# Group-pipeline rescheduling in the fused layer pair: diagonals read from the product banks, earlier kernel coefficients, and delayed square additions on GpSimd

A Trainium2 kernel in raw Bass, reviewed for correctness before it was run.

## The reference

~~~python
import numpy as np
import jax
import jax.numpy as jnp
def _softmax(x, axis=-1):
    return jax.nn.softmax(x, axis=axis)
def _gelu(x):
    return jax.nn.gelu(x, approximate=True)
def _silu(x):
    return jax.nn.silu(x)
def _sigmoid(x):
    return jax.nn.sigmoid(x)
def _layernorm(x, axis=-1, eps=1e-05):
    m = jnp.mean(x, axis=axis, keepdims=True)
    v = jnp.var(x, axis=axis, keepdims=True)
    return (x - m) / jnp.sqrt(v + eps)
def _scatter_add(tgt, idx, src, axis=0):
    return tgt.at[idx].add(src)
def _segment_sum(src, seg, n):
    return jax.ops.segment_sum(src, seg, n)
kernel_name = 'mk_adj_resnorm_d4_adj_r2_d67095'
def setup_inputs(seed: int=0):
    np.random.seed(seed)
    _w = jnp.asarray
    def _rec_inputs():
        import jax
        import jax.numpy as jnp
        _gk = jax.random.key(seed)
        x = 7.22e-05 + 1 * jax.random.normal(jax.random.fold_in(_gk, 1), (64, 128, 512), jnp.float32)
        _a = jax.random.bernoulli(jax.random.fold_in(_gk, 2), 0.03125, (128, 128))
        _a = jnp.logical_or(_a, jnp.swapaxes(_a, -1, -2))
        _a = jnp.logical_or(_a, jnp.eye(128, dtype=bool))
        _af = _a.astype(jnp.float32)
        _af = _af * jax.random.uniform(jax.random.fold_in(_gk, 3), (128, 128), jnp.float32, 0.05, 0.108252)
        adj = _af
        return (x, adj)
    x, adj = _rec_inputs()
    def _L0_gnn_setup():
        import jax, jax.numpy as jnp
        import numpy as np
        def _ada_gcn(xn, weight, bias):
            N, B, L = xn.shape
            x_norm = xn / jnp.maximum(jnp.linalg.norm(xn, axis=-1, keepdims=True), 1e-12)
            mean_sim = jnp.einsum('nbl,mbl->nm', x_norm, x_norm) / B
            k = max(int(N * 0.3), 1)
            _, idx = jax.lax.top_k(mean_sim, k + 1)
            rows = jnp.arange(N)[:, None]
            non_self = idx != rows
            order = jnp.cumsum(non_self.astype(jnp.int32), axis=1) - 1
            keep = non_self & (order < k)
            mask = jnp.zeros((N, N), dtype=bool).at[jnp.broadcast_to(rows, idx.shape), idx].set(keep)
            A = jnp.where(mask, mean_sim, jnp.zeros((), mean_sim.dtype))
            deg = A.sum(axis=0)
            dinv = jnp.where(deg > 0, jax.lax.rsqrt(deg), jnp.zeros((), deg.dtype))
            An = dinv[:, None] * A * dinv[None, :]
            xw = jnp.einsum('nbl,lo->nbo', xn, weight)
            out = jnp.einsum('sd,sbl->dbl', An, xw) + bias
            return out
        key = jax.random.key(seed)
        k1, k2 = jax.random.split(key)
        B, L, N = (32, 128, 512)
        x = jax.random.normal(k1, (B, L, N), dtype=jnp.float32)
        limit = float(np.sqrt(6.0 / (L + L)))
        weight = jax.random.uniform(k2, (L, L), dtype=jnp.float32, minval=-limit, maxval=limit)
        bias = jnp.zeros((L,), dtype=jnp.float32)
        return {'x': x, 'weight': weight, 'bias': bias}
    _L0_gnn_all = _L0_gnn_setup()
    _L0_gnn_in = {k: v for k, v in _L0_gnn_all.items() if k in ('bias',)}
    del _L0_gnn_all
    def _L1_gnn_setup():
        import jax, jax.numpy as jnp
        import numpy as np
        EPS = 1e-08
        def _row_stochastic_causal(A, causal_mask):
            A = A * causal_mask
            deg = jnp.maximum(A.sum(axis=-1, keepdims=True), EPS)
            return A / deg
        key = jax.random.key(seed)
        k = jax.random.split(key, 5)
        B, N, D = (4, 1024, 512)
        s = 1.0 / np.sqrt(D)
        h = jax.random.normal(k[0], (B, N, D), dtype=jnp.float32)
        W_lang = jax.random.normal(k[1], (D, D), dtype=jnp.float32) * s
        W_grav = jax.random.normal(k[2], (D, D), dtype=jnp.float32) * s
        W_V = jax.random.normal(k[3], (D, D), dtype=jnp.float32) * s
        W_O = jax.random.normal(k[4], (D, D), dtype=jnp.float32) * s
        causal_mask = jnp.tril(jnp.ones((N, N), dtype=jnp.float32))
        gate_logit = jnp.zeros((), jnp.float32)
        log_sigma = jnp.zeros((), jnp.float32)
        return {'h': h, 'causal_mask': causal_mask, 'W_lang': W_lang, 'W_grav': W_grav, 'W_V': W_V, 'W_O': W_O, 'gate_logit': gate_logit, 'log_sigma': log_sigma}
    _L1_gnn_all = _L1_gnn_setup()
    _L1_gnn_in = {k: v for k, v in _L1_gnn_all.items() if k in ('W_lang', 'W_grav', 'W_V', 'W_O', 'gate_logit', 'log_sigma')}
    del _L1_gnn_all
    def _L2_gnn_setup():
        import jax, jax.numpy as jnp
        import numpy as np
        def _ada_gcn(xn, weight, bias):
            N, B, L = xn.shape
            x_norm = xn / jnp.maximum(jnp.linalg.norm(xn, axis=-1, keepdims=True), 1e-12)
            mean_sim = jnp.einsum('nbl,mbl->nm', x_norm, x_norm) / B
            k = max(int(N * 0.3), 1)
            _, idx = jax.lax.top_k(mean_sim, k + 1)
            rows = jnp.arange(N)[:, None]
            non_self = idx != rows
            order = jnp.cumsum(non_self.astype(jnp.int32), axis=1) - 1
            keep = non_self & (order < k)
            mask = jnp.zeros((N, N), dtype=bool).at[jnp.broadcast_to(rows, idx.shape), idx].set(keep)
            A = jnp.where(mask, mean_sim, jnp.zeros((), mean_sim.dtype))
            deg = A.sum(axis=0)
            dinv = jnp.where(deg > 0, jax.lax.rsqrt(deg), jnp.zeros((), deg.dtype))
            An = dinv[:, None] * A * dinv[None, :]
            xw = jnp.einsum('nbl,lo->nbo', xn, weight)
            out = jnp.einsum('sd,sbl->dbl', An, xw) + bias
            return out
        key = jax.random.key(seed)
        k1, k2 = jax.random.split(key)
        B, L, N = (32, 128, 512)
        x = jax.random.normal(k1, (B, L, N), dtype=jnp.float32)
        limit = float(np.sqrt(6.0 / (L + L)))
        weight = jax.random.uniform(k2, (L, L), dtype=jnp.float32, minval=-limit, maxval=limit)
        bias = jnp.zeros((L,), dtype=jnp.float32)
        return {'x': x, 'weight': weight, 'bias': bias}
    _L2_gnn_all = _L2_gnn_setup()
    _L2_gnn_in = {k: v for k, v in _L2_gnn_all.items() if k in ('bias',)}
    del _L2_gnn_all
    def _L3_gnn_setup():
        import jax, jax.numpy as jnp
        import numpy as np
        DIM = 199
        K_HOP = 3
        def _khop_support(n, k):
            A = np.eye(n, dtype=np.float64)
            idx = np.arange(n)
            A[idx, (idx + 1) % n] = 1.0
            A[(idx + 1) % n, idx] = 1.0
            S = np.linalg.matrix_power(A, k)
            return (S > 0).astype(np.float32)
        key = jax.random.key(seed)
        kx, kk = jax.random.split(key)
        batch, n, f = (128, DIM, 512)
        x = jax.random.normal(kx, (batch, n, f), dtype=jnp.float32)
        support = jnp.asarray(_khop_support(n, K_HOP))
        limit = float(np.sqrt(6.0 / (n + n)))
        kernel = jax.random.uniform(kk, (n, n), minval=-limit, maxval=limit, dtype=jnp.float32)
        bias = jnp.zeros((f,), dtype=jnp.float32)
        return {'x': x, 'support': support, 'kernel': kernel, 'bias': bias}
    _L3_gnn_all = _L3_gnn_setup()
    _L3_gnn_in = {k: v for k, v in _L3_gnn_all.items() if k in ('bias',)}
    del _L3_gnn_all
    return {'x': x, 'adj': adj, 'L0_gnn_bias': _L0_gnn_in['bias'], 'L1_gnn_W_lang': _L1_gnn_in['W_lang'], 'L1_gnn_W_grav': _L1_gnn_in['W_grav'], 'L1_gnn_W_V': _L1_gnn_in['W_V'], 'L1_gnn_W_O': _L1_gnn_in['W_O'], 'L1_gnn_gate_logit': _L1_gnn_in['gate_logit'], 'L1_gnn_log_sigma': _L1_gnn_in['log_sigma'], 'L2_gnn_bias': _L2_gnn_in['bias'], 'L3_gnn_bias': _L3_gnn_in['bias']}
def reference(x, adj, L0_gnn_bias, L1_gnn_W_lang, L1_gnn_W_grav, L1_gnn_W_V, L1_gnn_W_O, L1_gnn_gate_logit, L1_gnn_log_sigma, L2_gnn_bias, L3_gnn_bias):
    import jax
    import jax.numpy as jnp
    def _L0_gnn_ref(x, weight, bias):
        import jax, jax.numpy as jnp
        import numpy as np
        def _ada_gcn(xn, weight, bias):
            N, B, L = xn.shape
            x_norm = xn / jnp.maximum(jnp.linalg.norm(xn, axis=-1, keepdims=True), 1e-12)
            mean_sim = jnp.einsum('nbl,mbl->nm', x_norm, x_norm) / B
            k = max(int(N * 0.3), 1)
            _, idx = jax.lax.top_k(mean_sim, k + 1)
            rows = jnp.arange(N)[:, None]
            non_self = idx != rows
            order = jnp.cumsum(non_self.astype(jnp.int32), axis=1) - 1
            keep = non_self & (order < k)
            mask = jnp.zeros((N, N), dtype=bool).at[jnp.broadcast_to(rows, idx.shape), idx].set(keep)
            A = jnp.where(mask, mean_sim, jnp.zeros((), mean_sim.dtype))
            deg = A.sum(axis=0)
            dinv = jnp.where(deg > 0, jax.lax.rsqrt(deg), jnp.zeros((), deg.dtype))
            An = dinv[:, None] * A * dinv[None, :]
            xw = jnp.einsum('nbl,lo->nbo', xn, weight)
            out = jnp.einsum('sd,sbl->dbl', An, xw) + bias
            return out
        xn = jnp.transpose(x, (2, 0, 1))
        num_levels = 1
        for _ in range(num_levels):
            xn = _ada_gcn(xn, weight, bias)
        return jnp.transpose(xn, (1, 2, 0))
    def _L1_gnn_ref(h, causal_mask, W_lang, W_grav, W_V, W_O, gate_logit, log_sigma):
        import jax, jax.numpy as jnp
        import numpy as np
        EPS = 1e-08
        def _row_stochastic_causal(A, causal_mask):
            A = A * causal_mask
            deg = jnp.maximum(A.sum(axis=-1, keepdims=True), EPS)
            return A / deg
        z_l = jnp.einsum('bnd,ed->bne', h, W_lang)
        z_g = jnp.einsum('bnd,ed->bne', h, W_grav)
        v = jnp.einsum('bnd,ed->bne', h, W_V)
        N = h.shape[-2]
        not_eye = 1.0 - jnp.eye(N, dtype=h.dtype)
        zn = z_l / jnp.maximum(jnp.linalg.norm(z_l, axis=-1, keepdims=True), EPS)
        A_l = jnp.maximum(jnp.einsum('bnd,bmd->bnm', zn, zn), 0.0) * not_eye
        sq = jnp.sum(z_g * z_g, axis=-1, keepdims=True)
        d2 = jnp.maximum(sq + jnp.swapaxes(sq, -1, -2) - 2.0 * jnp.einsum('bnd,bmd->bnm', z_g, z_g), 0.0)
        sigma = jnp.exp(log_sigma)
        A_g = jnp.exp(-d2 / (2.0 * sigma * sigma)) * not_eye
        K_l = _row_stochastic_causal(A_l, causal_mask)
        K_g = _row_stochastic_causal(A_g, causal_mask)
        w_l = jax.nn.sigmoid(gate_logit)
        K = w_l * K_l + (1.0 - w_l) * K_g
        out = jnp.einsum('bnm,bmd->bnd', K, v)
        return jnp.einsum('bnd,ed->bne', out, W_O)
    def _L2_gnn_ref(x, weight, bias):
        import jax, jax.numpy as jnp
        import numpy as np
        def _ada_gcn(xn, weight, bias):
            N, B, L = xn.shape
            x_norm = xn / jnp.maximum(jnp.linalg.norm(xn, axis=-1, keepdims=True), 1e-12)
            mean_sim = jnp.einsum('nbl,mbl->nm', x_norm, x_norm) / B
            k = max(int(N * 0.3), 1)
            _, idx = jax.lax.top_k(mean_sim, k + 1)
            rows = jnp.arange(N)[:, None]
            non_self = idx != rows
            order = jnp.cumsum(non_self.astype(jnp.int32), axis=1) - 1
            keep = non_self & (order < k)
            mask = jnp.zeros((N, N), dtype=bool).at[jnp.broadcast_to(rows, idx.shape), idx].set(keep)
            A = jnp.where(mask, mean_sim, jnp.zeros((), mean_sim.dtype))
            deg = A.sum(axis=0)
            dinv = jnp.where(deg > 0, jax.lax.rsqrt(deg), jnp.zeros((), deg.dtype))
            An = dinv[:, None] * A * dinv[None, :]
            xw = jnp.einsum('nbl,lo->nbo', xn, weight)
            out = jnp.einsum('sd,sbl->dbl', An, xw) + bias
            return out
        xn = jnp.transpose(x, (2, 0, 1))
        num_levels = 1
        for _ in range(num_levels):
            xn = _ada_gcn(xn, weight, bias)
        return jnp.transpose(xn, (1, 2, 0))
    def _L3_gnn_ref(x, support, kernel, bias):
        import jax, jax.numpy as jnp
        import numpy as np
        DIM = 199
        K_HOP = 3
        def _khop_support(n, k):
            A = np.eye(n, dtype=np.float64)
            idx = np.arange(n)
            A[idx, (idx + 1) % n] = 1.0
            A[(idx + 1) % n, idx] = 1.0
            S = np.linalg.matrix_power(A, k)
            return (S > 0).astype(np.float32)
        W = support * kernel
        out = jnp.einsum('bnf,nm->bmf', x, W)
        out = out + bias
        return out
    x = _layernorm(x + _L0_gnn_ref(x, adj, L0_gnn_bias), axis=-1)
    x = _layernorm(x + _L1_gnn_ref(x, adj, L1_gnn_W_lang, L1_gnn_W_grav, L1_gnn_W_V, L1_gnn_W_O, L1_gnn_gate_logit, L1_gnn_log_sigma), axis=-1)
    x = _layernorm(x + _L2_gnn_ref(x, adj, L2_gnn_bias), axis=-1)
    x = _layernorm(x + _L3_gnn_ref(x, adj, adj, L3_gnn_bias), axis=-1)
    return x
_drawn_inputs = setup_inputs
def setup_inputs(seed=0):
    import zlib
    import numpy as np
    out = dict(_drawn_inputs(seed))
    spreads = {'L0_gnn_bias': (0.0, 0.1), 'L2_gnn_bias': (0.0, 0.1), 'L3_gnn_bias': (0.0, 0.1)}
    factors = {}
    for name, (base, spread) in spreads.items():
        noise = np.random.default_rng([zlib.crc32(name.encode()), seed]).standard_normal(out[name].shape)
        drawn = base * np.exp(spread * noise) if base else spread * noise
        out[name] = jnp.asarray(drawn.astype(out[name].dtype))
    for name, factor in factors.items():
        out[name] = (out[name] * factor).astype(out[name].dtype)
    return out
~~~

## The kernel before

This version passed the check below.

Parts that the change does not touch are left out, as marked.

~~~python
from contextlib import ExitStack
from itertools import count
import numpy as np
import concourse.bass as bass
from concourse import mybir
F32 = mybir.dt.float32
F32R = mybir.dt.float32r
ALU = mybir.AluOpType
ACT = mybir.ActivationFunctionType
AX = mybir.AxisListType
P = 128
N = 512
CH = N // P
GRP = 4
SGRP = 8
TOP = max(int(N * 0.3), 1)
LN_EPS = 1e-5
NORM_EPS = 1e-12
EPS = 1e-8
NEVER = -2.0 ** 126
CHOSEN = -2.0 ** 127
TRI = [0, 512, 896, 1152]
TRI_W = 1280
HALF = P // 2
RING = 32
SQ = 6
AN, U, WOV, AFTER_WEIGHTS = 0, 8, 18, 26
AFTER_RING = AFTER_WEIGHTS + RING
STAGE, PARTS, NORMED, SPARE, WORK, EXTRA, SLOTS = 64, 72, 76, 80, 84, 89, 97
SERIAL = count()
# ... lines 31 to 34 left out
def scope(nc, ctx):
    own = lambda name: f"{name}_{next(SERIAL)}"
    sb = lambda name, shape, dt=F32: ctx.enter_context(nc.sbuf_tensor(own(name), shape, dt))
    ps = lambda name, shape=(P, 512): ctx.enter_context(nc.psum_tensor(own(name), list(shape), F32))
    taken = []
    def sem(name):
        taken.append(nc.alloc_semaphore(own(name)))
# ... lines 42 to 59 left out
def constants(nc, ctx, s):
# ... lines 61 to 71 left out
    def fill(pool):
        nc.gpsimd.memset(s.ident[:], 0.0).then_inc(blank, 1)
        nc.gpsimd.memset(s.ones_r[:].bitcast(F32), 1.0).then_inc(blank, 1)
        pool.wait_ge(blank, 2)
# ... lines 76 to 90 left out
def small_inputs(nc, s, sb, sem, adj, bias0, bias2, gate, log_sigma):
# ... lines 92 to 101 left out
    def exponentials(act):
        act.wait_ge(loaded, 80)
        nc.scalar.activation(egate[:, 0:1], gate_sb[:], ACT.Exp, scale=-1.0).then_inc(act_done, 1)
        nc.scalar.activation(s.inv_s2[:], lsig_sb[:], ACT.Exp, scale=-2.0).then_inc(act_done, 1)
    def shape(dve):
        dve.wait_ge(loaded, 80)
        nc.vector.scalar_tensor_tensor(out=s.adj_ne[:], in0=s.ident[:], scalar=-1.0, in1=s.ones_r[:].bitcast(F32),
                                       op0=ALU.mult, op1=ALU.add).then_inc(dve_done, 1)
        nc.vector.tensor_tensor(res_w[:], s.adj[:], s.adj[:], ALU.mult).then_inc(dve_done, 1)
        dve.wait_ge(dve_done, 2)
        nc.vector.tensor_tensor(s.adj_ne[:], s.adj_ne[:], s.adj[:], ALU.mult).then_inc(dve_done, 1)
        nc.vector.tensor_tensor(res_w[:], res_w[:], s.ident[:], ALU.add).then_inc(dve_done, 1)
        dve.wait_ge(dve_done, 4)
        nc.vector.tensor_copy(s.res_w_hi[:], res_w[:]).then_inc(dve_done, 1)
        dve.wait_ge(dve_done, 5)
        nc.vector.tensor_tensor(s.res_w_lo[:], res_w[:], s.res_w_hi[:].bitcast(F32), ALU.subtract).then_inc(dve_done, 1)
    def gates(dve):
        dve.wait_ge(act_done, 2)
        nc.vector.tensor_scalar(egate[:, 1:2], egate[:, 0:1], 1.0, None, ALU.add).then_inc(gates_done, 1)
        dve.wait_ge(gates_done, 1)
        nc.vector.reciprocal(s.w_l[:], egate[:, 1:2]).then_inc(gates_done, 1)
        dve.wait_ge(gates_done, 2)
        nc.vector.tensor_scalar(s.w_g[:], s.w_l[:], -1.0, 1.0, ALU.mult, ALU.add).then_inc(gates_done, 1)
    return load, exponentials, shape, gates
class Layout:
# ... lines 127 to 133 left out
class Sums:
# ... lines 135 to 140 left out
    def normalise(self, dve, i, x, by, factors):
        dve.wait_ge(self.scale_ready, factors)
        if i >= 4:
            dve.wait_ge(self.hi_ready, i - 3)
        self.nc.vector.tensor_tensor(self.xn[:, i % 4, :], x, by[:], ALU.mult).then_inc(self.normed, 1)
    def high_part(self, act, i):
        act.wait_ge(self.normed, i + 1)
# ... lines 148 to 177 left out
class Norms:
# ... lines 179 to 184 left out
    def adds(self, j, since=0):
        return sum(min(max(j - b.first, 1 if j >= b.first else 0), b.size - 1)
                   for b in self.blocks if since <= b.first <= j)
    def add(self, vector, j, added, since=0):
        block = self.block_of[j]
        acc = self.acc[:, block.g % 2, :]
        k = j - block.first
        one = self.sq(j - 1) if k == 1 else acc
        return vector.tensor_tensor(acc, one, self.sq(j), ALU.add).then_inc(added, 1)
    def columns(self, block):
        return self.banks[block.g % 2][:, 0:CH * block.size]
# ... lines 196 to 202 left out
    def invert(self, dve, block):
        w = CH * block.size
        dve.wait_ge(self.n2_ok, block.g + 1)
        self.nc.vector.tensor_scalar(self.n2[:, 0:w], self.columns(block), NORM_EPS * NORM_EPS, None,
                                     ALU.max).then_inc(self.capped, 1)
        dve.wait_ge(self.capped, block.g + 1)
        if block.g:
# ... lines 210 to 223 left out
def first_similarity(nc, s, sb, sem, x, xr, banks, consts, small):
# ... lines 225 to 268 left out
    def scalar(act):
# ... lines 270 to 289 left out
        exponentials(act)
    def add(eng, vector, j, added):
        block = block_of[j]
        eng.wait_ge(squared, j + 1)
# ... lines 294 to 322 left out
    def tensor(pe):
        def block_sums(block):
            summed(pe, block.last - 1)
            if block.g >= 2:
                pe.wait_ge(sums.normed, blocks[block.g - 2].last)
            norms.sums(pe, block)
        def spread(block):
# ... lines 330 to 345 left out
def adjacency(nc, s, sb, sem, banks, weights, later, early):
# ... lines 347 to 414 left out
    def vector(dve):
        def mask(c):
            own = work[:, c, 8 + c * P:8 + (c + 1) * P]
            nc.vector.scalar_tensor_tensor(out=own, in0=s.ident[:], scalar=NEVER, in1=sim[:, c, c * P:(c + 1) * P],
                                           op0=ALU.mult, op1=ALU.add).then_inc(masked, 1)
        def mark(p, c):
            nc.vector.match_replace(work[:, c, :], best[:, c, :], work[:, c, :], CHOSEN).then_inc(marked[p], 1)
        def largest(p):
            pair = (2 * p, 2 * p + 1)
            dve.sem_inc(marked[p], 2)
            with dve.Fori(0, rounds) as r:
                for k, c in enumerate(pair):
                    dve.wait_ge(marked[p], 2 * r + k + 1)
                    own_step(dve, passed)
                    nc.vector.max(best[:, c, :], work[:, c, :]).then_inc(found[p], 1)
                for k, c in enumerate(pair):
                    dve.wait_ge(found[p], 2 * r + k + 1)
                    own_step(dve, passed)
                    mark(p, c)
            if rest:
                for k, c in enumerate(pair):
                    dve.wait_ge(marked[p], 2 * rounds + k + 1)
                    nc.vector.max(best[:, c, :], work[:, c, :]).then_inc(found[p], 1)
                dve.wait_ge(found[p], 2 * (rounds + 1))
                nc.vector.memset(best[:, 2 * p:2 * p + 2, rest:8], NEVER).then_inc(found[p], 1)
                dve.wait_ge(found[p], 2 * (rounds + 1) + 1)
                for c in pair:
                    mark(p, c)
            dve.wait_ge(lower, CH - 1)
            for k, c in enumerate(pair):
                dve.wait_ge(marked[p], 2 * (rounds + (1 if rest else 0)) + k + 1)
                nc.vector.scalar_tensor_tensor(out=sim[:, c, :], in0=row_of(c), scalar=CHOSEN, in1=sim[:, c, :],
                                               op0=ALU.is_equal, op1=ALU.mult).then_inc(chosen, 1)
        nc.vector.tensor_copy(hl_sb[:, 3, :], at.hl[3]).then_inc(dve_hl, 1)
        nc.vector.tensor_copy(hl_sb[:, 2, :], at.hl[2]).then_inc(dve_hl, 1)
        nc.vector.memset(work[:, :, 0:8], NEVER)
        dve.wait_ge(act_hl, 1)
        nc.vector.tensor_tensor(part, at.hh[0], hl_sb[:, 0, :], ALU.add).then_inc(parted, 1)
        dve.wait_ge(t0_made, 1)
        dve.wait_ge(parted, 1)
        nc.vector.tensor_tensor(sim[:, 0, :], g[:], part, ALU.add).then_inc(row0, 1)
        dve.wait_ge(row0, 1)
        nc.vector.tensor_copy(row_of(0), sim[:, 0, :]).then_inc(row0, 1)
# ... lines 458 to 469 left out
        dve.wait_ge(summed, 1)
        nc.vector.tensor_scalar(deg[:], g[:, 0:CH], 1.0 / nb, 1e-37, ALU.mult, ALU.max).then_inc(dve_done, 1)
        nc.vector.tensor_scalar(pos[:], g[:, 0:CH], 0.0, None, ALU.is_gt).then_inc(dve_done, 1)
        dve.wait_ge(rooted, 1)
        nc.vector.reciprocal(root[:], root[:]).then_inc(dve_done, 1)
        dve.wait_ge(dve_done, 3)
        nc.vector.tensor_tensor(dinv[:], root[:], pos[:], ALU.mult).then_inc(dve_done, 1)
        dve.wait_ge(dve_done, 4)
        nc.vector.tensor_scalar(dcol[:], dinv[:], 1.0 / nb, None, ALU.mult).then_inc(dve_done, 1)
        dve.wait_ge(dve_done, 5)
        dve.wait_ge(spread, 1)
        for c in range(CH + 2):
            if c < CH:
                nc.vector.scalar_tensor_tensor(out=row_of(c), in0=sim[:, c, :], scalar=dcol[:, c:c + 1],
                                               in1=h[:], op0=ALU.mult, op1=ALU.mult).then_inc(made_an, 1)
            if c >= 2:
                dve.wait_ge(hi_ready, c - 1)
# ... lines 487 to 576 left out
    def scalar(act):
# ... lines 578 to 583 left out
        def take_weights(n):
# ... lines 585 to 597 left out
            else:
                if w > P:
                    copy(tmp[:, k % 2, P:w], bank[:, P:w])
                nc.scalar.activation(tmp[:, k % 2, 0:P], bank[:, 0:P], ACT.Copy, scale=0.5).then_inc(out, 1)
                d = dst[name][0][:, TRI[c]:TRI[c] + w]
            act.wait_ge(out, n + 1)
# ... lines 604 to 665 left out
def statistics(nc, dve, y, stats, mean_var, var_eps, neg_mean, y_ok, stats_ok, n, passed):
# ... lines 667 to 672 left out
    nc.vector.tensor_scalar(var_eps, mean_var[:, 1:2], LN_EPS, None, ALU.add)
    nc.vector.tensor_scalar(neg_mean, mean_var[:, 0:1], -1.0, None, ALU.mult).then_inc(stats_ok, 1)
def inverse_root(nc, pool, root, bias, var_eps, neg_mean, neghalf, stats_ok, root_ok, n):
    pool.wait_ge(stats_ok, 3 * n)
    nc.gpsimd.tensor_tensor(root, var_eps, neghalf, ALU.pow).then_inc(root_ok, 1)
    pool.wait_ge(root_ok, 2 * n - 1)
    nc.gpsimd.tensor_tensor(bias, neg_mean, root, ALU.mult).then_inc(root_ok, 1)
HL = ("hi", "lo")
TAIL = {"scaled": 0, "k_sum": 1, "k_turned": 1, "kt": 4, "l1": [3, 6, 9, 12], "residual": [5, 8, 11, 14],
        "stats": [10, 14, 17, 20], "norm": [12, 16, 19, 22], "root_1": 8, "spread_1": 14, "sums_2": 17, "invert_2": 19,
        "root_2": 20, "spread_2": 22, "squares_3": 25, "sums_3": 42, "invert_3": 44, "root_3": 44, "spread_3": 45}
AHEAD = 3
BLOCK = 16
HILO = [(0, 0), (0, 1), (1, 0)]
def gnn_layer_pair(nc, s, sb, sem, banks, adj, x, xw_dram, x_loaded, xw_in, out, u_l, u_g, wov):
# ... lines 688 to 780 left out
    def sync(sp):
# ... lines 782 to 836 left out
        for p in range(8, nb // 2):
            if p >= 16:
                sp.wait_ge(sums.normed, 2 * (p - 16) + 2)
            if 2 * p == WOV:
                sp.wait_ge(v_made, GRP + nb)
                sp.wait_ge(m_made, 2 + CH * groups)
            if 2 * p == from_m:
                sp.wait_ge(tg_ok, groups)
                sp.wait_ge(as_t, groups)
                sp.wait_ge(kg_ok, nb)
            if 2 * p + 1 == from_xb:
                sp.wait_ge(yb_ok, GRP + nb)
# ... lines 849 to 857 left out
    def tensor(pe):
        def turn(gp, g, ga, following):
# ... lines 860 to 902 left out
            def mprod(c):
# ... lines 904 to 907 left out
                for i in range(GRP):
                    for n, (a, b) in enumerate(HILO):
                        mm = nc.tensor.matmul(mp[i // 2][:, (i % 2) * 256:(i % 2) * 256 + 256], ht[a][:, c, i, :],
                                              y[b][:, c % 2, i, :, :].rearrange("p k n -> p (k n)"),
                                              start=(c == 0 and n == 0 and i % 2 == 0),
                                              stop=(c == CH - 1 and n == 2), skip_group_check=True)
                mm.then_inc(m_made, 1)
            def vprod(i):
                if i < 2:
# ... lines 917 to 924 left out
            def m_l_turned():
                pe.wait_ge(m_ok, 2 * (g + 1))
                pe.wait_ge(kt_lo_ok, g + 1)
                for i in range(GRP):
# ... lines 929 to 940 left out
            def k_turned():
                pe.wait_ge(k_ok, GRP * (gp + 1))
                for i in range(GRP):
                    mm = nc.tensor.transpose(tr[0][:, i * P:(i + 1) * P], k_g[:, i, :], s.ident[:])
# ... lines 945 to 973 left out
            A, B, C = ga is not None, g is not None, gp is not None
            last, nearly = C and not B, B and C and not A
            if last:
                for i in range(nb):
                    if i == 0:
                        pe.wait_ge(kl_ok, nb)
                    sums.squares(pe, i)
                    for k in (2, 3):
# ... lines 982 to 1042 left out
            if B:
                m_g_turned()
                a_s_turned()
                if nearly:
                    spread(0)
                vprod(3)
                pe.wait_ge(tg_ok, g + 1)
        turns_without_squares(pe, turn)
    def scalar(act):
        copy = lambda o, i: nc.scalar.activation(o, i, ACT.Copy)
        def turn(gp, g, ga, following, rounds):
            def ht_hi(i):
                act.wait_ge(ht_made, GRP * ga + i + 1)
                act.wait_ge(v_made, GRP * ga + i + 1)
                act.wait_ge(m_made, 2 + GRP * ga)
                copy(ht[0][:, :, i, :], ht_ps[i % 2][:].rearrange("p (c n) -> p c n", c=CH)).then_inc(ht_hi_ok, 1)
            def xw_hi_(i, ga=ga):
                act.wait_ge(xw_in[i % 2], 16 * (2 * ga + i // 2 + 1))
                act.wait_ge(l0_made, GRP * ga + i + 1)
                copy(xw_hi[:, i % 2, :], xw[:, i % 2, :]).then_inc(xw_hi_ok, 1)
            def norm_a(i):
                act.wait_ge(rs_a_ok, 2 * (GRP * ga + i + 1))
                act.wait_ge(xb_ok, GRP * ga + i + 1)
                nc.scalar.activation(xa[:, i, :], ya[:, i % 2, :], ACT.Identity, scale=rs_a[:, i % 2:i % 2 + 1],
                                     bias=nb_a[:, i % 2:i % 2 + 1]).then_inc(xa_ok, 1)
            def y_hi(c):
                for k in range(2):
                    act.wait_ge(y_made, 8 * g + 2 * c + k + 1)
                    act.wait_ge(m_made, CH * g + c + 1)
                    copy(y[0][:, c % 2, :, k, :], yp[k][:].rearrange("p (i n) -> p i n", i=GRP)).then_inc(y_hi_ok, 1)
            def v_hi(i):
                act.wait_ge(v_made, GRP + GRP * g + i + 1)
                copy(v[0][:, i, :], yp[i % 2][:]).then_inc(v_hi_ok, 1)
            def m_out():
                act.wait_ge(m_made, 2 + CH * (g + 1))
                for k in range(2):
                    copy(m[:, 2 * k:2 * k + 2, :, :].rearrange("p i k n -> p (i k n)"), mp[k][:]).then_inc(m_ok, 1)
            def less_diagonal():
                for i in range(GRP):
                    act.wait_ge(mnn_ok, 8 * g + GRP + i + 1)
                    nc.scalar.activation(m[:, i, 1, :], m[:, i, 1, :], ACT.Identity,
                                         bias=mnn[:, i, 1:2]).then_inc(mq_ok, 1)
            def scale_l():
                act.wait_ge(sl_ok, g + 1)
                act.wait_ge(r_ok, g + 1)
                for i in range(GRP):
                    nc.scalar.activation(a_s[:, i, :], a_l[:, i, :], ACT.Relu, scale=r_l[:, i:i + 1]).then_inc(as_ok, 1)
            def kernel_l_scaled():
                act.wait_ge(cf_ok, gp + 1)
                for i in range(GRP):
                    nc.scalar.activation(k_l[:, i, :], k_l[:, i, :], ACT.Identity,
                                         scale=small[:, 4, i:i + 1]).then_inc(ka_ok, 1)
            def exp_g():
                act.wait_ge(cl_ok, g + 1)
                nc.scalar.activation(a_g[:], a_g[:], ACT.Exp, scale=s.inv_s2[:, 0:1]).then_inc(eg_ok, 1)
            def kt_hi():
                act.wait_ge(kt_made, gp + 1)
                copy(kt[0][:].rearrange("p i n -> p (i n)"), tr[0][:]).then_inc(kt_hi_ok, 1)
            def norm_b(i):
                act.wait_ge(rs_b_ok, 2 * (GRP * gp + i + 1))
                nc.scalar.activation(xo[:, i, :], xo[:, i, :], ACT.Identity, scale=rs_b[:, i:i + 1],
                                     bias=nb_b[:, i:i + 1]).then_inc(xo_ok, 1)
            def square_round(r):
# ... lines 1106 to 1119 left out
            A, B, C = ga is not None, g is not None, gp is not None
            last, nearly = C and not B, B and C and not A
            if last:
                for i in range(nb):
                    if i >= AHEAD:
# ... lines 1125 to 1201 left out
            if B:
                exp_g()
            if nearly:
                sums.high_part(act, 0)
                square_round(rounds[1])
                for i in range(1, AHEAD):
                    sums.high_part(act, i)
            if A:
                ht_hi(3)
            if B:
                v_hi(3)
        act.sem_inc(m_made, 2)
        act.sem_inc(v_made, GRP)
        for i in range(GRP):
            act.sem_inc(stored[i], 16)
        turns(act, turn)
    def gpsimd(pool):
        def turn(gp, g, ga, following, rounds):
            def keep(i):
                if g is None:
                    return
                pool.wait_ge(xa_ok, GRP * g + i + 1)
# ... lines 1224 to 1226 left out
            def root_a(i):
                j = slice(i % 2, i % 2 + 1)
                if ga is not None:
                    inverse_root(nc, pool, rs_a[:, j], nb_a[:, j], ve_a[:, j], nm_a[:, j],
                                 s.neghalf[:, 0:1], st_a_ok, rs_a_ok, GRP * ga + i + 1)
            def root_b(i):
                j = slice(i, i + 1)
                if gp is not None:
                    inverse_root(nc, pool, rs_b[:, j], nb_b[:, j], ve_b[:, j], nm_b[:, j],
                                 s.neghalf[:, 0:1], st_b_ok, rs_b_ok, GRP * gp + i + 1)
            def add_round(r):
                for t in range(GRP * r, GRP * r + GRP):
                    k, j = t // BLOCK, t % BLOCK
                    if j == 0:
                        continue
                    pool.wait_ge(squared, t + 1)
                    if j == 1:
                        if k >= 3:
                            pool.wait_ge(n2_ok, k - 2)
                        nc.gpsimd.tensor_tensor(acc[:, k % 3, :], sq[:, (t - 1) % GRP, :], sq[:, t % GRP, :],
                                                ALU.add).then_inc(added, 2)
                    else:
                        pool.wait_ge(added, GRP + t)
                        nc.gpsimd.tensor_tensor(acc[:, k % 3, :], acc[:, k % 3, :], sq[:, t % GRP, :],
                                                ALU.add).then_inc(added, 1)
            last = ga is None and g is None
            root_a(0)
            root_b(0)
            root_b(1)
            keep(0)
            root_a(1)
            root_b(2)
            root_b(3)
            keep(1)
            root_a(2)
            keep(2)
            keep(3)
            root_a(3)
            for r in rounds[:1]:
                add_round(r)
            if last:
                for r in range((nb - BLOCK) // GRP, nb // GRP):
                    add_round(r)
            if g is not None:
                pool.wait_ge(q_ok, g + 1)
                nc.gpsimd.tensor_tensor(r_l[:], q_l[:], s.neghalf[:], ALU.pow).then_inc(r_ok, 1)
            for r in rounds[1:]:
                add_round(r)
        pool.sem_inc(xb_ok, GRP)
        pool.sem_inc(added, GRP)
        turns_one_by_one(turn)
    def vector(dve):
        def lo_part(lo, full, hi, done):
            nc.vector.tensor_tensor(lo, full, hi.bitcast(F32), ALU.subtract).then_inc(done, 1)
        def turn(gp, g, ga, following):
            def ht_lo(i):
                dve.wait_ge(ht_hi_ok, GRP * ga + i + 1)
                lo_part(ht[1][:, :, i, :], ht_ps[i % 2][:].rearrange("p (c n) -> p c n", c=CH), ht[0][:, :, i, :], ht_lo_ok)
            def xw_lo_(i, ga=ga):
                dve.wait_ge(xw_hi_ok, GRP * ga + i + 1)
                lo_part(xw_lo[:, i % 2, :], xw[:, i % 2, :], xw_hi[:, i % 2, :], xw_lo_ok)
            def residual_a(i):
                dve.wait_ge(l0_made, 2 + GRP * ga + i + 1)
                if not first(ga) or i >= 2:
                    dve.wait_ge(xa_ok, GRP * ga + i - 1)
                dve.wait_ge(x_loaded[i], 16 * (ga + 1))
                nc.vector.scalar_tensor_tensor(out=ya[:, i % 2, :], in0=l0_ps[i % 2][:], scalar=s.b0[:, 0:1],
                                               in1=xin[:, i, :], op0=ALU.add, op1=ALU.add).then_inc(ya_ok, 1)
            def stats_a(i):
                j = slice(i % 2, i % 2 + 1)
                statistics(nc, dve, ya[:, i % 2, :], st_a[:, i % 2, :], mv_a[:, i % 2, :], ve_a[:, j], nm_a[:, j],
                           ya_ok, st_a_ok, GRP * ga + i + 1, passed)
            def y_lo(c):
                for k in range(2):
                    dve.wait_ge(y_hi_ok, 8 * g + 2 * c + k + 1)
                    lo_part(y[1][:, c % 2, :, k, :], yp[k][:].rearrange("p (i n) -> p i n", i=GRP),
                            y[0][:, c % 2, :, k, :], y_lo_ok)
            def v_lo(i):
                dve.wait_ge(v_hi_ok, GRP * g + i + 1)
                lo_part(v[1][:, i, :], yp[i % 2][:], v[0][:, i, :], v_lo_ok)
            def diagonals():
                dve.wait_ge(m_ok, 2 * (g + 1))
                for k, sign in enumerate((1.0, -1.0)):
                    for i in range(GRP):
                        nc.vector.tensor_tensor_reduce(out=(a_l, a_g)[k][:, i, :], in0=m[:, i, k, :], in1=s.ident[:],
                                                       scale=sign, scalar=0.0, op0=ALU.mult, op1=ALU.add,
                                                       accum_out=mnn[:, i, k:k + 1]).then_inc(mnn_ok, 1)
                        if k and i == 0:
                            dve.wait_ge(mnn_ok, 8 * g + GRP)
                            nc.vector.tensor_scalar(q_l[:], mnn[:, :, 0], 2.0, EPS * EPS,
                                                    ALU.mult, ALU.max).then_inc(q_ok, 1)
            def metric_l():
                dve.wait_ge(ml_t, g + 1)
                nc.vector.tensor_tensor(a_l[:], m[:, :, 0, :], tr[0][:].rearrange("p (i n) -> p i n", i=GRP),
                                        ALU.add).then_inc(sl_ok, 1)
            def kernel_l():
                dve.wait_ge(as_t, g + 1)
                for i in range(GRP):
                    nc.vector.tensor_tensor_reduce(out=k_l[:, i, :], in0=mp[0][:, i * P:(i + 1) * P], in1=s.adj_ne[:],
                                                   scale=1.0, scalar=0.0, op0=ALU.mult, op1=ALU.add,
                                                   accum_out=deg[:, 0, i:i + 1]).then_inc(kl_ok, 1)
            def distances():
                dve.wait_ge(mg_t, g + 1)
                nc.vector.tensor_tensor(a_g[:], m[:, :, 1, :], tr[1][:].rearrange("p (i n) -> p i n", i=GRP),
                                        ALU.add).then_inc(tg_ok, 1)
                dve.wait_ge(tg_ok, g + 1)
                nc.vector.tensor_scalar(a_g[:], a_g[:], 0.0, None, ALU.min).then_inc(cl_ok, 1)
            def kernel_g():
                dve.wait_ge(eg_ok, g + 1)
                for i in range(GRP):
                    nc.vector.tensor_tensor_reduce(out=k_g[:, i, :], in0=a_g[:, i, :], in1=s.adj_ne[:], scale=1.0,
                                                   scalar=0.0, op0=ALU.mult, op1=ALU.add,
                                                   accum_out=deg[:, 1, i:i + 1]).then_inc(kg_ok, 1)
            def coefficients():
                n = 3 * gp
                dve.wait_ge(kl_ok, GRP * (gp + 1))
                nc.vector.tensor_tensor(deg[:, 0, :], r_l[:], deg[:, 0, :], ALU.mult).then_inc(sm_ok, 1)
                dve.wait_ge(kg_ok, GRP * (gp + 1))
                dve.wait_ge(sm_ok, n + 1)
                nc.vector.tensor_scalar(small[:, 0:2, :], deg[:], EPS, None, ALU.max).then_inc(sm_ok, 1)
                dve.wait_ge(sm_ok, n + 2)
                nc.vector.reciprocal(small[:, 2:4, :], small[:, 0:2, :]).then_inc(sm_ok, 1)
                dve.wait_ge(sm_ok, n + 3)
                nc.vector.scalar_tensor_tensor(out=small[:, 4, :], in0=r_l[:], scalar=s.w_l[:, 0:1],
                                               in1=small[:, 2, :], op0=ALU.mult, op1=ALU.mult).then_inc(cf_ok, 1)
                nc.vector.tensor_scalar(small[:, 5, :], small[:, 3, :], s.w_g[:, 0:1], None, ALU.mult).then_inc(sg_ok, 1)
            def kernel_sum():
                dve.wait_ge(sg_ok, gp + 1)
                for i in range(GRP):
                    dve.wait_ge(ka_ok, GRP * gp + i + 1)
                    nc.vector.scalar_tensor_tensor(out=k_g[:, i, :], in0=k_g[:, i, :], scalar=small[:, 5, i:i + 1],
                                                   in1=k_l[:, i, :], op0=ALU.mult, op1=ALU.add).then_inc(k_ok, 1)
            def kt_lo():
                dve.wait_ge(kt_hi_ok, gp + 1)
                lo_part(kt[1][:].rearrange("p i n -> p (i n)"), tr[0][:], kt[0][:].rearrange("p i n -> p (i n)"), kt_lo_ok)
            def residual_b(i):
                dve.wait_ge(l1_made, GRP * gp + i + 1)
                dve.wait_ge(xb_ok, GRP + GRP * gp + i + 1)
                dve.wait_ge(stored[i], 16 * (gp + 1))
                nc.vector.tensor_tensor(xo[:, i, :], tr[0][:] if last else mp[i % 2][:], xb[:, i, :],
                                        ALU.add).then_inc(yb_ok, 1)
            def stats_b(i):
                dve.wait_ge(yb_ok, GRP + GRP * gp + i + 1)
                j = slice(i, i + 1)
                statistics(nc, dve, xo[:, i, :], st_b[:, i, :], mv_b[:, i, :], ve_b[:, j], nm_b[:, j],
                           yb_ok, st_b_ok, GRP * gp + i + 1, passed)
            def invert(k, m):
                dve.wait_ge(n2_ok, k + m)
                columns = banks[6][:, 0:m * CH * BLOCK] if k < 2 else sums_columns(k)
                part = lambda of: of[:, k:k + m, :].rearrange("p a n -> p (a n)")
                nc.vector.tensor_scalar(part(n2), columns, NORM_EPS * NORM_EPS, None, ALU.max).then_inc(capped, m)
                dve.wait_ge(capped, k + m)
                nc.vector.reciprocal(part(inv2), part(n2)).then_inc(inverted, m)
            def normalise(i):
                dve.wait_ge(x_back[i // 2 % 16], 16 * (i // 32 + 1))
                sums.normalise(dve, i, xres[:, i, :], factor_bank(i // BLOCK), i // BLOCK + 1)
            A, B, C = ga is not None, g is not None, gp is not None
            last, nearly = C and not B, B and C and not A
            if last:
                for i in range(nb):
                    if i >= AHEAD:
                        normalise(i)
                        sums.low_part(dve, i - 1)
                    if i == 0:
                        coefficients()
                    if i == TAIL["k_sum"]:
                        kernel_sum()
                    if i == TAIL["kt"]:
                        kt_lo()
                    if i in TAIL["residual"]:
                        residual_b(TAIL["residual"].index(i))
                    if i in TAIL["stats"]:
                        stats_b(TAIL["stats"].index(i))
                    for k in (2, 3):
                        if i == TAIL[f"invert_{k}"]:
                            invert(k, 1)
                sums.low_part(dve, nb - 1)
                return
            if first(ga):
                residual_a(0)
                xw_lo_(2)
                stats_a(0)
                residual_a(1)
                xw_lo_(3)
                stats_a(1)
                for i in (2, 3):
                    residual_a(i)
                    stats_a(i)
                for i in range(GRP):
                    ht_lo(i)
                xw_lo_(0, following)
                return
            if C:
                coefficients()
            if A:
                xw_lo_(1)
            if C:
                kernel_sum()
            if A:
                residual_a(0)
            if B:
                y_lo(0)
            if C:
                kt_lo()
            if nearly:
                invert(0, 2)
            if A:
                stats_a(0)
            if C:
                residual_b(0)
                residual_b(1)
            if A:
                residual_a(1)
            if B:
                y_lo(1)
# ... lines 1442 to 1462 left out
            if A:
                residual_a(3)
                stats_a(3)
            if following is not None:
                xw_lo_(0, following)
            if B:
                v_lo(0)
                diagonals()
                v_lo(1)
                metric_l()
            if A:
                ht_lo(0)
                ht_lo(1)
            if B:
                v_lo(2)
            if A:
                ht_lo(2)
            if B:
                distances()
                kernel_l()
            if nearly:
                normalise(0)
            if B:
                kernel_g()
            if nearly:
                for i in range(1, AHEAD):
                    normalise(i)
                    sums.low_part(dve, i - 1)
            if A:
                ht_lo(3)
            if B:
                v_lo(3)
        dve.sem_inc(v_lo_ok, GRP)
        dve.sem_inc(kt_lo_ok, 1)
        dve.sem_inc(yb_ok, GRP)
        turns_without_squares(dve, turn)
    def first_roundings(act):
        act.sem_inc(l0_made, 2)
        for i in range(2):
            act.wait_ge(xw_in[i], 16)
            nc.scalar.activation(xw_hi[:, i, :], xw[:, i, :], ACT.Copy).then_inc(xw_hi_ok, 1)
    def first_remainders(dve):
        for i in range(2):
            dve.wait_ge(xw_hi_ok, i + 1)
            nc.vector.tensor_tensor(xw_lo[:, i, :], xw[:, i, :], xw_hi[:, i, :].bitcast(F32),
                                    ALU.subtract).then_inc(xw_lo_ok, 1)
# ... lines 1509 to 1512 left out
def last_layers(nc, s, sb, sem, banks, adj, x, xw, bias3, out):
# ... lines 1514 to 1541 left out
    def of_step(g, ga, i):
        b = (g, i) if g is not None else None
        a = ((ga, i - 1) if ga is not None else None) if i else ((g, GRP - 1) if g is not None else None)
        kinds = slice(0 if a else 1, 2 if b else 1)
# ... lines 1546 to 1618 left out
    def scalar(act):
# ... lines 1620 to 1625 left out
        def normalise(b, a, kinds, step, slot):
            if a or b:
                act.wait_ge(rs_ok, 2 * step - 2)
            if a:
                n = GRP * a[0] + a[1] + 1
                nc.scalar.activation(xa[:, a[1], :], xa[:, a[1], :], ACT.Identity,
                                     scale=rs[:, slot, 0:1], bias=nbias[:, slot, 0:1]).then_inc(xa_ok, 1)
                act.wait_ge(xa_ok, n)
                act.wait_ge(l3_made, n)
                nc.scalar.activation(x_hi[:, a[1], :], xa[:, a[1], :], ACT.Copy).then_inc(x_hi_ok, 1)
            if b:
                nc.scalar.activation(xo[:, slot, :], xo[:, slot, :], ACT.Identity,
                                     scale=rs[:, slot, 1:2], bias=nbias[:, slot, 1:2]).then_inc(xo_ok, 1)
        act.sem_inc(l3_made, GRP)
        for i in range(GRP):
# ... lines 1641 to 1643 left out
    def gpsimd(pool):
# ... lines 1645 to 1648 left out
        def turn(gp, g, ga, more):
            for i in range(GRP):
# ... lines 1651 to 1654 left out
                if a or b:
# ... lines 1656 to 1660 left out
                    nc.gpsimd.tensor_tensor(nbias[:, i, kinds], nm[:, i, kinds], rs[:, i, kinds],
                                            ALU.mult).then_inc(rs_ok, 1)
                low_part(step_before(gp, g, ga, i)[1])
        def low_part(a):
# ... lines 1665 to 1672 left out
    def vector(dve):
        def turn(gp, g, ga, more):
            for i in range(GRP):
# ... lines 1676 to 1678 left out
                if b:
                    n_b = GRP * g + i + 1
                    dve.wait_ge(l3_made, GRP + n_b)
                    dve.wait_ge(stored[i], 16 * (g + 1))
                    nc.vector.tensor_tensor(xo[:, i, :], l3_ps[i % 2][:], b3[:], ALU.add).then_inc(yb_ok, 1)
                if a:
                    n_a = GRP * a[0] + a[1] + 1
                    dve.wait_ge(l2_made, 2 + n_a)
                    dve.wait_ge(x_loaded[a[1]], 16 * (a[0] + 1))
                    nc.vector.scalar_tensor_tensor(out=xa[:, a[1], :], in0=l2_ps[a[1] % 2][:],
                                                   scalar=s.b2[:, 0:1], in1=xin[:, a[1], :],
                                                   op0=ALU.add, op1=ALU.add).then_inc(ya_ok, 1)
                if b:
                    dve.wait_ge(yb_ok, 2 + n_b)
# ... lines 1693 to 1706 left out
                nc.vector.tensor_scalar(ve[:, i, kinds], mv[:, i, kinds, 1], LN_EPS, None, ALU.add)
                nc.vector.tensor_scalar(nm[:, i, kinds], mv[:, i, kinds, 0], -1.0, None, ALU.mult).then_inc(st_ok, 1)
        dve.sem_inc(yb_ok, 2)
        dve.wait_ge(b3_in, 16)
# ... lines 1711 to 1714 left out
def adj_resnorm_kernel(nc, x, adj, bias0, w_lang, w_grav, w_v, w_o, gate, log_sigma, bias2, bias3, out):
    nb = x.shape[0]
    assert x.shape[1:] == (P, N) and nb % SGRP == 0 and nb <= P
    between = nc.dram_tensor("between", [nb, P, N], F32, kind="Internal").ap()
    xw_dram = nc.dram_tensor("xw_dram", [nb, P, N], F32, kind="Internal").ap()
# ... lines 1720 to 1780 left out
_INS = ["x", "adj", "L0_gnn_bias", "L1_gnn_W_lang", "L1_gnn_W_grav", "L1_gnn_W_V", "L1_gnn_W_O",
        "L1_gnn_gate_logit", "L1_gnn_log_sigma", "L2_gnn_bias", "L3_gnn_bias"]
def kernel(**inputs):
# ... lines 1784 to 1787 left out
    for name in _INS:
# ... lines 1789 to 1792 left out
        args.append(nc.dram_tensor(f"in_{name}", a.shape, mybir.dt.from_np(a.dtype), kind="ExternalInput").ap())
    shape = inputs["x"].shape
    out = nc.dram_tensor("out_0", shape, F32, kind="ExternalOutput").ap()
# ... lines 1796 to 1799 left out
~~~

## The change

The change shortens the critical stretch of each pipeline turn. VectorE takes the diagonals of the two metric products directly from the PSUM banks `mp`, working on one bank while ScalarE copies the other into `m`. The row coefficients are computed at the end of the turn that made the kernels, so the next turn can begin scaling at once. GpSimd adds the previous turn's squares after `kernel_sum`, which keeps those additions away from the roots and from `r_l`.

~~~diff
--- before.py
+++ after.py
@@ -1075,12 +1075,14 @@
                 copy(v[0][:, i, :], yp[i % 2][:]).then_inc(v_hi_ok, 1)
             def m_out():
                 act.wait_ge(m_made, 2 + CH * (g + 1))
                 for k in range(2):
+                    if k:
+                        act.wait_ge(mnn_ok, 8 * g + GRP)
                     copy(m[:, 2 * k:2 * k + 2, :, :].rearrange("p i k n -> p (i k n)"), mp[k][:]).then_inc(m_ok, 1)
             def less_diagonal():
-                for i in range(GRP):
-                    act.wait_ge(mnn_ok, 8 * g + GRP + i + 1)
+                for i in (2, 3, 0, 1):
+                    act.wait_ge(mnn_ok, 8 * g + (7 + i if i < 2 else GRP))
                     nc.scalar.activation(m[:, i, 1, :], m[:, i, 1, :], ACT.Identity,
                                          bias=mnn[:, i, 1:2]).then_inc(mq_ok, 1)
             def scale_l():
                 act.wait_ge(sl_ok, g + 1)
@@ -1248,9 +1250,14 @@
                     else:
                         pool.wait_ge(added, GRP + t)
                         nc.gpsimd.tensor_tensor(acc[:, k % 3, :], acc[:, k % 3, :], sq[:, t % GRP, :],
                                                 ALU.add).then_inc(added, 1)
-            last = ga is None and g is None
+            last, nearly = ga is None and g is None, ga is None and g is not None and gp is not None
+            delayed = (rounds[0] - 1,) if rounds and rounds[0] else ()
+            if gp is not None and not last:
+                pool.wait_ge(k_ok, GRP * (gp + 1))
+            for r in delayed:
+                add_round(r)
             root_a(0)
             root_b(0)
             root_b(1)
             keep(0)
@@ -1261,10 +1268,10 @@
             root_a(2)
             keep(2)
             keep(3)
             root_a(3)
-            for r in rounds[:1]:
-                add_round(r)
+            if nearly:
+                add_round(rounds[0])
             if last:
                 for r in range((nb - BLOCK) // GRP, nb // GRP):
                     add_round(r)
             if g is not None:
@@ -1304,18 +1311,22 @@
             def v_lo(i):
                 dve.wait_ge(v_hi_ok, GRP * g + i + 1)
                 lo_part(v[1][:, i, :], yp[i % 2][:], v[0][:, i, :], v_lo_ok)
             def diagonals():
-                dve.wait_ge(m_ok, 2 * (g + 1))
-                for k, sign in enumerate((1.0, -1.0)):
-                    for i in range(GRP):
-                        nc.vector.tensor_tensor_reduce(out=(a_l, a_g)[k][:, i, :], in0=m[:, i, k, :], in1=s.ident[:],
-                                                       scale=sign, scalar=0.0, op0=ALU.mult, op1=ALU.add,
-                                                       accum_out=mnn[:, i, k:k + 1]).then_inc(mnn_ok, 1)
-                        if k and i == 0:
-                            dve.wait_ge(mnn_ok, 8 * g + GRP)
-                            nc.vector.tensor_scalar(q_l[:], mnn[:, :, 0], 2.0, EPS * EPS,
-                                                    ALU.mult, ALU.max).then_inc(q_ok, 1)
+                def pair(half, k):
+                    for i in (2 * half, 2 * half + 1):
+                        at = (i % 2) * 256 + k * P
+                        nc.vector.tensor_tensor_reduce(out=(a_l, a_g)[k][:, i, :], in0=mp[half][:, at:at + P],
+                                                       in1=s.ident[:], scale=(1.0, -1.0)[k], scalar=0.0, op0=ALU.mult,
+                                                       op1=ALU.add, accum_out=mnn[:, i, k:k + 1]).then_inc(mnn_ok, 1)
+                dve.wait_ge(m_made, 2 + CH * (g + 1))
+                pair(1, 0)
+                pair(1, 1)
+                dve.wait_ge(m_ok, 2 * g + 1)
+                pair(0, 0)
+                pair(0, 1)
+                dve.wait_ge(mnn_ok, 8 * g + 6)
+                nc.vector.tensor_scalar(q_l[:], mnn[:, :, 0], 2.0, EPS * EPS, ALU.mult, ALU.max).then_inc(q_ok, 1)
             def metric_l():
                 dve.wait_ge(ml_t, g + 1)
                 nc.vector.tensor_tensor(a_l[:], m[:, :, 0, :], tr[0][:].rearrange("p (i n) -> p i n", i=GRP),
                                         ALU.add).then_inc(sl_ok, 1)
@@ -1337,12 +1348,12 @@
                     nc.vector.tensor_tensor_reduce(out=k_g[:, i, :], in0=a_g[:, i, :], in1=s.adj_ne[:], scale=1.0,
                                                    scalar=0.0, op0=ALU.mult, op1=ALU.add,
                                                    accum_out=deg[:, 1, i:i + 1]).then_inc(kg_ok, 1)
             def coefficients():
-                n = 3 * gp
-                dve.wait_ge(kl_ok, GRP * (gp + 1))
+                n = 3 * g
+                dve.wait_ge(kl_ok, GRP * (g + 1))
                 nc.vector.tensor_tensor(deg[:, 0, :], r_l[:], deg[:, 0, :], ALU.mult).then_inc(sm_ok, 1)
-                dve.wait_ge(kg_ok, GRP * (gp + 1))
+                dve.wait_ge(kg_ok, GRP * (g + 1))
                 dve.wait_ge(sm_ok, n + 1)
                 nc.vector.tensor_scalar(small[:, 0:2, :], deg[:], EPS, None, ALU.max).then_inc(sm_ok, 1)
                 dve.wait_ge(sm_ok, n + 2)
                 nc.vector.reciprocal(small[:, 2:4, :], small[:, 0:2, :]).then_inc(sm_ok, 1)
@@ -1386,10 +1397,8 @@
                 for i in range(nb):
                     if i >= AHEAD:
                         normalise(i)
                         sums.low_part(dve, i - 1)
-                    if i == 0:
-                        coefficients()
                     if i == TAIL["k_sum"]:
                         kernel_sum()
                     if i == TAIL["kt"]:
                         kt_lo()
@@ -1415,10 +1424,8 @@
                 for i in range(GRP):
                     ht_lo(i)
                 xw_lo_(0, following)
                 return
-            if C:
-                coefficients()
             if A:
                 xw_lo_(1)
             if C:
                 kernel_sum()
@@ -1483,8 +1490,9 @@
             if nearly:
                 normalise(0)
             if B:
                 kernel_g()
+                coefficients()
             if nearly:
                 for i in range(1, AHEAD):
                     normalise(i)
                     sums.low_part(dve, i - 1)
~~~

## The check

The check is the build for the chip, then a run in the instruction-level simulator with its race detector on. The run must end, and the outputs must be finite and agree with the reference within bounds. The ways it can end:

A. it passes
B. a data race: two accesses to the same memory (SBUF, PSUM or DRAM) that nothing orders, a PSUM bank conflict among them
C. a semaphore race: a wait that different increments can meet, or an increment or clear that is not ordered with a wait and can change what the wait sees
D. deadlock or hang: instructions wait on each other for ever, whether the build finds the cycle, the simulator stops, or the run times out
E. NaN or inf turns up in an output or on the way
F. wrong values: finite, but they differ from the reference by more than the check allows
G. a read of memory that was never written or still holds another tile's data, or an access out of bounds
H. the build refuses the kernel: no space, an operand or instruction that the hardware rules do not allow, or a check of the builder such as low-precision accumulation
I. the chip stops the program with an error

## The review, before the run

**1. `m` between `m_out` and `less_diagonal` on ScalarE (least trusted).**
- The second copy in `m_out` writes `m[:, 2:4, :, :]` and raises `m_ok` to 2g+2. `less_diagonal` now starts with i = 2 and rewrites `m[:, 2, 1, :]` in place.
- Its only wait is `mnn_ok >= 8g+4`. `m_out` already waited for that value before issuing the second copy, so the wait proves nothing about the copy's completion.
- In the old version the wait was 8g+5 or more. VectorE reached that only after `dve.wait_ge(m_ok, 2 * (g + 1))`, so both copies were ordered. That edge is gone.
- The new `dve.wait_ge(m_ok, 2 * g + 1)` covers only rows 0 and 1, and those rows come last.
- On ScalarE and GpSimd the kernel does not rely on program order alone between conflicting accesses. `act.wait_ge(xa_ok, n)` stands between two activations on `xa`. `act.wait_ge(out, n + 1)` and `pool.wait_ge(root_ok, 2 * n - 1)` do the same job elsewhere.
- A hidden ScalarE wait between the two calls could still supply the edge, for instance through something PE signals after `m_l_turned`. A `v_hi(1)` there waits on `v_made`, which need not follow `m_ok`.

**2. Order of `mq_ok`.** Increments now mean rows 2, 3, 0, 1. This is safe if `m_g_turned` waits for the whole group. A per-row wait would transpose row 0 too early. The body is not shown.

**3. PSUM banks.**
- VectorE reads `mp[1]` while ScalarE copies `mp[0]`. ScalarE touches `mp[1]` only after four reductions, and VectorE touches `mp[0]` only after `m_ok` 2g+1. There is no overlap.
- The next write to `mp[0]` is `a_s_turned`. It follows `as_ok`, then `sl_ok`, then `metric_l`, which VectorE issues after the diagonals. Safe.
- `m_ok` 2g+2 now implies that VectorE has finished with `mp[1]`. Safe.

**4. Counts on `mnn_ok`.** The order is rows 2, 3 (k=0), rows 2, 3 (k=1), rows 0, 1 (k=0), rows 0, 1 (k=1). `q_l` at 8g+6 has all four k=0 values. Rows 0 and 1 at 8g+7 and 8g+8 match 7+i. The total of 8 per group is unchanged.

**5. Indices.** `(i % 2) * 256 + k * P` matches the matmul output and the `(k n)` layout of its right operand. One PSUM input and one SBUF input is the form `kernel_l` already uses.

**6. New deadlock edges.**
- ScalarE's second copy waits for VectorE's diagonals, which sit behind `xw_lo_(0, following)` and `v_lo(0)`. ScalarE must therefore issue `xw_hi_` and `v_hi(0)` before `m_out`. VectorE's order suggests it does, but that part is hidden.
- Pool's `k_ok` wait requires `kernel_l_scaled` to precede the turn's square round, because that round waits for `added`. This is also plausible.

**7. Coefficients.**
- `n = 3 * g` gives three `sm_ok` per group, and each group is visited once.
- `r_l` is ready through `as_t`, which `kernel_l` waits for.
- `small[:, 4]` of the previous group has been read, because `kernel_sum` waited for `ka_ok`.
- `deg` and `k_l` keep their order on VectorE. Safe.

**8. Pool rounds.**
- One round per turn appears to run up to the `nearly` turn, which has two. Each turn adds the previous round. `nearly` adds rounds[0]-1, rounds[0] and rounds[1], and the last turn adds the final block. Nothing is skipped or doubled.
- After round r-1 `added` stands at 4(r+1), which suits a four-slot `sq`.

**9. Numerics and memory.** The values are the same ones in fp32 taken from PSUM, so accuracy is unchanged. No new uninitialised read appears.

The weakest place is `less_diagonal` for rows 2 and 3. It performs a read-modify-write on bytes that an unawaited activation on the same engine is writing.

Chances: A 28%, B 53%, C 1%, D 12%, E 1%, F 2%, G 1%, H 1%, I 1%.

Forecast: B.

## The result

The version failed with a data race.

~~~text
RaceCondition: Single-core race (core 0)
READ(m_195_1960) without proper synchronization with prior op WRITE(m_195_1960) which is Activation instruction #285, but this READ is only synchronized with Activation instructions through #283.
Prior Instruction I-5523 : ACT Activation wait:S[mnn_ok_252]>=4 out=[dt.float32@m_195_1960_set+512:[[1024, 128], [1, 512]]] in=[dt.float32@bank1_24_set:[[512, 128], [1, 512]], 0, 1, 0] func=ActivationFunctionType.Copy  update:S[m_ok_248]++1
Current Instruction I-5528 : ACT Activation wait:S[mnn_ok_252]>=4 out=[dt.float32@m_195_1960_set+640:[[1024, 128], [1, 128]]] in=[dt.float32@m_195_1960_set+640:[[1024, 128], [1, 128]], dt.float32@mnn_206_set+5:[[8, 128], [1, 1]], 1, 0] func=ActivationFunctionType.Identity  update:S[mq_ok_255]++1
~~~

## The repair

A later version passed the same check. Against the failing version:

~~~diff
--- before.py
+++ after.py
@@ -1074,18 +1074,19 @@
                 act.wait_ge(v_made, GRP + GRP * g + i + 1)
                 copy(v[0][:, i, :], yp[i % 2][:]).then_inc(v_hi_ok, 1)
             def m_out():
                 act.wait_ge(m_made, 2 + CH * (g + 1))
                 for k in range(2):
                     if k:
                         act.wait_ge(mnn_ok, 8 * g + GRP)
                     copy(m[:, 2 * k:2 * k + 2, :, :].rearrange("p i k n -> p (i k n)"), mp[k][:]).then_inc(m_ok, 1)
             def less_diagonal():
+                act.wait_ge(m_ok, 2 * (g + 1))
                 for i in (2, 3, 0, 1):
                     act.wait_ge(mnn_ok, 8 * g + (7 + i if i < 2 else GRP))
                     nc.scalar.activation(m[:, i, 1, :], m[:, i, 1, :], ACT.Identity,
                                          bias=mnn[:, i, 1:2]).then_inc(mq_ok, 1)
             def scale_l():
                 act.wait_ge(sl_ok, g + 1)
                 act.wait_ge(r_ok, g + 1)
                 for i in range(GRP):
                     nc.scalar.activation(a_s[:, i, :], a_l[:, i, :], ACT.Relu, scale=r_l[:, i:i + 1]).then_inc(as_ok, 1)
~~~

## Why

**The fault.** The second copy in `m_out` writes rows 2 and 3 of `m`. The in-place step in `less_diagonal` then reads row 2 with nothing proving that the copy has finished. Both instructions run on ScalarE.

**The two accesses in the message.**
- `m` is laid out as 4 rows of 2 × 128 floats, 1024 per partition.
- The prior instruction writes 512 elements at offset 512. That is `m[:, 2:4, :, :]`, the k = 1 trip of `m_out`.
- The current instruction reads and writes 128 elements at offset 640 = 2·256 + 128. That is `m[:, 2, 1, :]`, the first trip of `for i in (2, 3, 0, 1):`.
- Its bias operand is `mnn` at +5 = 2·2 + 1, which is `mnn[:, 2, 1:2]`.
- Both instructions wait for `mnn_ok` >= 4. With `8 * g + GRP` that is g = 0, the first group.

**Why the wait orders nothing.**
- The four increments that bring `mnn_ok` to 4 come from `pair(1, 0)` and `pair(1, 1)` on VectorE. Before them in `diagonals` stands only `dve.wait_ge(m_made, 2 + CH * (g + 1))`. They read `mp[1]`, never `m`, and do not wait on `m_ok`.
- The copy itself waits for the same 4, so it starts after those increments. Meeting the wait a second time says nothing about the copy's end.
- The detector therefore finds the read ordered only through activation #283, while the copy is #285.

**What carried the edge before.** The old `diagonals` began with `dve.wait_ge(m_ok, 2 * (g + 1))`, so every `mnn_ok` increment of group g came after both copies. The old `act.wait_ge(mnn_ok, 8 * g + GRP + i + 1)` passed that order back to ScalarE through VectorE. Reading the diagonals from PSUM removed their need for the data in `m`, and the order went with it.

The new `dve.wait_ge(m_ok, 2 * g + 1)` restores it only for the first copy. Rows 0 and 1 wait for 8g+7 and 8g+8, which lie behind that line. Rows 2 and 3 have no such path. The tool names row 2. Row 3 has the same wait and the same gap in the printed code, but no message shows it.

**The repair.** One line is added at the head of `less_diagonal`: `act.wait_ge(m_ok, 2 * (g + 1))`.
- In the printed code `m_ok` is raised only by the two copies, once per copy, so 2g+2 means that both copies of group g have completed. ScalarE then reads finished rows.
- This is a real completion wait on the bytes concerned, so it cures the fault and does not merely silence the checker.
- It adds no cycle, since both increments come from instructions earlier in ScalarE's own order.

The repair changes nothing else. The order (2, 3, 0, 1), the PSUM diagonals, the gate between the two copies, the moved `coefficients()` and the delayed square rounds all stand in the version that passed. None of them is a fault on its own under this check, and the deadlock edges feared in `m_out` and at Pool's `k_ok` wait did not close.

**Not settled.** The code between the calls of `m_out` and `less_diagonal` is left out. The message does show that nothing there ordered the copy before the read. Whether the values would have come out wrong was not run.

## On a chip

Harm on a chip is possible but not shown. The Trainium skill's page "VectorE: DVE Perf Modes" reports stale same-engine reads without a semaphore, including a ScalarE accumulator output used as the next instruction's scale, and its page "ScalarE: Activation LUTs" says that back-to-back ACTIVATEs overlap by about 93 ns. Row 2's slice is the second quarter of the copy, not its tail, and the instructions in between are left out, so whether this read would in fact be stale is not known.

## The review in hindsight

The review was right in letter, place and mechanism. The deciding step was to ask what the wait proves: "`m_out` already waited for that value before issuing the second copy, so the wait proves nothing about the copy's completion." It then found the old edge, from both copies through VectorE's `m_ok` wait to `mnn_ok`, and saw that `2 * g + 1` restores it only for rows 0 and 1. It also drew from lines such as `act.wait_ge(xa_ok, n)` that this kernel waits on its own completions within one engine.

It left open whether a hidden ScalarE wait could supply the edge, and the tool closed that. The 12% on a deadlock rested on orderings it could not see; the repaired version keeps those waits and passes. No step of the review is contradicted by the runs.

## What to carry to other kernels

When a consumer is moved from a copy to the copy's source, list everything that its old wait ordered for other instructions, because an edge that ran through it may vanish. A wait for a value that the producing instruction itself had to wait for cannot prove that the producer has finished. When two instructions on ScalarE, VectorE or GpSimd touch the same bytes and at least one writes them, look for a wait that leads back, directly or through another engine, to the completion of the first one or of a later compute instruction on that engine, or for an explicit drain between them, since program order alone did not satisfy the checker here.
